# A change to a kernel

A Trainium2 kernel in raw Bass. Each change is traced through the code before it is run; then its result is given, and at the end why.

## The inputs

From the reference program:

~~~python
kernel_name = 'mk_flamingo_gated_d4_seqx_r4_d1a5c8'
~~~

The reference program's inputs, by name, type and shape:

~~~text
x: float32 [2, 1024, 256]
ctx_1024: float32 [2, 64, 256]
fside_BxS2_0: float32 [2, 64]
mask_BxSxS2_ik1: int32 [2, 1024, 64]
g_xattn: float32 [4]
g_ffn: float32 [4]
L0_xattn_Wq: float32 [256, 256]
L0_xattn_Wk: float32 [256, 256]
L0_xattn_Wv: float32 [256, 256]
L0_xattn_Wo: float32 [256, 256]
L0_ffn_Wg: float32 [8, 256]
L0_ffn_W1: float32 [8, 256, 1024]
L0_ffn_b1: float32 [8, 1024]
L0_ffn_W2: float32 [8, 1024, 256]
L0_ffn_b2: float32 [8, 256]
L1_xattn_Wq: float32 [256, 256]
L1_xattn_Wk: float32 [256, 256]
L1_xattn_Wv: float32 [256, 256]
L1_xattn_Wo: float32 [256, 256]
L1_ffn_ln1_w: float32 [256]
L1_ffn_ln2_w: float32 [256]
L1_ffn_Wq: float32 [256, 256]
L1_ffn_bq: float32 [256]
L1_ffn_Wk: float32 [256, 64]
L1_ffn_bk: float32 [64]
L1_ffn_Wv: float32 [256, 64]
L1_ffn_bv: float32 [64]
L1_ffn_qn_w: float32 [16]
L1_ffn_kn_w: float32 [16]
L1_ffn_Wg: float32 [16, 16]
L1_ffn_bg: float32 [16]
L1_ffn_Wo: float32 [256, 256]
L1_ffn_bo: float32 [256]
L1_ffn_Wr: float32 [256, 8]
L1_ffn_br: float32 [8]
L1_ffn_W1: float32 [8, 256, 1024]
L1_ffn_b1: float32 [8, 1024]
L1_ffn_W2: float32 [8, 512, 256]
L1_ffn_b2: float32 [8, 256]
L2_xattn_Wq: float32 [256, 256]
L2_xattn_bq: float32 [256]
L2_xattn_Wk: float32 [256, 256]
L2_xattn_bk: float32 [256]
L2_xattn_Wv: float32 [256, 256]
L2_xattn_bv: float32 [256]
L2_ffn_weight_q: int8 [256, 256]
L2_ffn_weight_scale: float32 [256]
L2_ffn_bias: float32 [256]
L3_xattn_ln_media_w: float32 [256]
L3_xattn_ln_media_b: float32 [256]
L3_xattn_ln_lat_w: float32 [256]
L3_xattn_ln_lat_b: float32 [256]
L3_xattn_Wq: float32 [256, 512]
L3_xattn_Wk: float32 [256, 512]
L3_xattn_Wv: float32 [256, 512]
L3_xattn_Wout: float32 [512, 256]
L3_ffn_gate_w: float32 [16, 256]
L3_ffn_w1: float32 [16, 128, 256]
L3_ffn_w2: float32 [16, 256, 128]
L3_ffn_sfc1: float32 [512, 256]
L3_ffn_sfc2: float32 [512, 256]
L3_ffn_sfc3: float32 [256, 512]
~~~

## The kernel

This version passes the check below. Parts that the changes do not touch are left out, as marked.

~~~python
from contextlib import ExitStack
import numpy as np
import concourse.bass as bass
from concourse import mybir
ALU = mybir.AluOpType
ACT = mybir.ActivationFunctionType
AX = mybir.AxisListType
F32 = mybir.dt.float32
BF16 = mybir.dt.bfloat16
I32 = mybir.dt.int32
U32 = mybir.dt.uint32
I8 = mybir.dt.int8
NT = 16
# ... lines 14 to 34 left out
class Engine:
    def __init__(self, sem):
        self.sem, self.n, self.queue, self.seen = sem, 0, [], {}
    def wait(self, *marks):
        for m in marks:
# ... lines 40 to 45 left out
            if self.seen.get(sem.name, 0) < v:
                self.seen[sem.name] = v
                self.queue.append(lambda e, sem=sem, v=v: e.wait_ge(sem, v))
    def op(self, fn, *marks):
        self.wait(*marks)
        self.n += 1
        self.queue.append(lambda e: fn(e).then_inc(self.sem, 1))
        return (self.sem, self.n)
    def step(self, fn, *marks):
        self.wait(*marks)
        self.queue.append(fn)
    def dma(self, lot, fn, *marks):
        self.wait(*marks)
        lot.n += 16
        self.queue.append(lambda e: fn(e).then_inc(lot.sem, 16))
# ... lines 61 to 64 left out
class Lot:
    def __init__(self, sem):
        self.sem, self.n = sem, 0
    def all(self):
        return (self.sem, self.n)
# ... lines 70 to 74 left out
def build(nc, d, out):
    with ExitStack() as ctx:
        arena = ctx.enter_context(nc.sbuf_tensor("arena", [128, 53200], F32))
# ... lines 78 to 84 left out
        PE, ACTE, DVE, POOL, SP = (Engine(sem(n)) for n in ("pe", "act", "dve", "pool", "sp"))
# ... lines 86 to 90 left out
        def view(off, *dims):
            n = int(np.prod(dims))
            v = arena[:, off:off + n]
            if len(dims) == 1:
                return v
            names = "abcdef"[:len(dims)]
            return v.rearrange(f"p ({' '.join(names)}) -> p {' '.join(names)}",
                               **{k: s for k, s in zip(names, dims)})
        X = view(0, NT, 256)
        XN = view(4096, NT, 256)
        oXT, oAW, oW, oR, oC = 8192, 12288, 16384, 32768, 49152
        XT = view(oXT, 2, 2048)
# ... lines 103 to 108 left out
        ST = view(oT, NT, 6)
# ... lines 110 to 114 left out
        TG = view(oT + 192, 8)
# ... lines 116 to 122 left out
        bank_free = [None] * 8
# ... lines 124 to 155 left out
                              *marks)
        for e_ in range(3):
            load_w0(e_)
        load_w0(3, l_z.all())
        DVE.wait(t_c)
        ACTE.wait(t_c)
        PE.wait(t_c)
        POOL.wait(t_c)
        t_tg = ACTE.op(lambda e: e.activation(TG, view(oS, 8), ACT.Tanh))
        t_idb = DVE.op(lambda e: e.tensor_copy(idb, ident))
        t_onb = DVE.op(lambda e: e.tensor_copy(onb, ones))
        DVE.wait(t_tg, t_onb, t_idb)
        PE.wait(t_onb)
        tX = list(t_x)
        def rstd(g, scale, eps, mark, src, dst):
# ... lines 171 to 182 stand in the diff
            def norm(g, m):
# ... lines 184 to 195 stand in the diff
                b = banks[i % len(banks)]
                pt = psum[:, b, :].rearrange("p (t k q) -> p t k q", t=2, k=2)
                fs = []
                for t in range(2):
                    for k in range(2):
                        fs.append(lambda e, t=t, k=k, i=i, pt=pt: e.transpose(
                            pt[:, t, k, :], src(2 * i + t)[:, 128 * k:128 * k + 128], ident))
                m = group(fs, marks[2 * i], marks[2 * i + 1], bank_free[b])
                ov = dst[:, :, 256 * i:256 * i + 256].rearrange("p k (t q) -> p t k q", t=2)
                if cols is None:
                    m = ACTE.op(lambda e, ov=ov, pt=pt: e.activation(ov, pt, ACT.Copy), m, war)
                else:
                    for k in range(2):
                        m2 = ACTE.op(lambda e, ov=ov, pt=pt, k=k: e.activation(
                            ov[:, :, k, :], pt[:, :, k, :], ACT.Identity, bias=cols[1][:, k:k + 1],
                            scale=cols[0][:, k:k + 1]), m, war)
                    m = m2
                bank_free[b] = m
                done += [m, m]
# ... lines 215 to 220 stand in the diff
        VS = view(oR + 6688, 2, 8, 34)
        KC = view(oR + 7232, 2, 128)
        MX = view(oR + 7488, 2, 16)
        SMX = view(oR + 7520, 8)
        SSM = view(oR + 7528, 8)
        SRC_ = view(oR + 7536, 8)
        RC = view(oR + 7544, 2, 16)
        def xattn(L, entry):
            gate = TG[:, L:L + 1]
            Wt = view(oAW + 2048 * (L % 2), 4, 2, 256)
            tw = t_aw[L]
            b_ = bank_free
            kp = psum[:, 0, 0:256]
            fs = [mm(kp[:, 128 * o:128 * o + 128], Wt[:, 1, k, 128 * o:128 * o + 128], ctxT[:, k, :], k == 0, k == 1)
                  for o in range(2) for k in range(2)]
# ... lines 236 to 249 left out
                        bc(cst("hm"), 2, 64), ALU.mult), mk)
            vp = psum[:, 1, :].rearrange("p (b n) -> p b n", b=2)
            fs = [mm(vp[64 * h:64 * h + 64, b, :], ctxT[:, k, 64 * b:64 * b + 64], Wt[:, 2, k, :], k == 0, k == 1)
                  for b in range(2) for h in range(2) for k in range(2)]
            m = group(fs, b_[1])
            mz = POOL.op(lambda e: e.memset(VP, 0.0), entry)
            for h in range(2):
                mo = POOL.op(lambda e, h=h: e.memset(VP[64 * h:64 * h + 64, :, :, 32 + h:33 + h], 1.0), mz)
            for h in range(2):
                for b in range(2):
                    ov = VP[64 * h:64 * h + 64, b, :, 16 * h:16 * h + 16]
                    iv = vp[64 * h:64 * h + 64, b, :].rearrange("p (q h c) -> p q h c", h=2, c=16)[:, :, h, :]
                    if L == 2:
                        bv = sml("bvb")[64 * h:64 * h + 64, :].rearrange("p (q h c) -> p q h c", h=2, c=16)[:, :, h, :]
                        t_v = DVE.op(lambda e, ov=ov, iv=iv, bv=bv: e.tensor_tensor(ov, iv, bv, ALU.add), m, mo)
# ... lines 265 to 271 stand in the diff
                for o in range(2):
                    b = 2 + (2 * c + o) % 4
                    m = group([mm(psum[:, b, :], Wt[:, 0, k, 128 * o:128 * o + 128], XT[:, k, 512 * c:512 * c + 512],
                                  k == 0, k == 1) for k in range(2)], tT[4 * c], tT[4 * c + 3], b_[b])
                    if L == 2:
                        m = ACTE.op(lambda e, b=b, o=o, c=c: e.activation(
                            qT[:, o, 512 * c:512 * c + 512], psum[:, b, :], ACT.Identity,
                            bias=sml("bqc")[:, o:o + 1]), m, entry)
                    else:
                        m = ACTE.op(lambda e, b=b, o=o, c=c: e.activation(
# ... lines 282 to 289 stand in the diff
                rc = RC[:, t % 2, :].rearrange("p (q h) -> p q h", h=2)
                m1 = DVE.op(lambda e: e.reciprocal(rc, pv[:, :, 32:34]), m)
                ov = ON[:, t % 2, :].rearrange("p (q h c) -> p q h c", q=8, h=2)
                m2 = DVE.op(lambda e: e.tensor_tensor(
                    ov, pv[:, :, 0:32].rearrange("p q (h c) -> p q h c", h=2), bc(rc, 3, 16), ALU.mult),
                    m1, marks.get(("tr", t - 2)))
                bank_free[bank] = m2
                return m2
            def tr_o(t, m):
                pt = psum[:, 7, 0:256].rearrange("p (k q) -> p k q", k=2)
                m = group([lambda e, k=k: e.transpose(pt[:, k, :], ON[:, t % 2, 128 * k:128 * k + 128], ident)
                           for k in range(2)], m, bank_free[7])
                marks["tr", t] = m
                m = ACTE.op(lambda e: e.activation(OT[:, t % 2, :, :], pt, ACT.Copy), m, marks.get(("wo", t - 2)))
                bank_free[7] = m
                return m
            def w_o(t, m, bank=7):
                po = psum[:, bank, 0:256]
# ... lines 308 to 316 stand in the diff
                    t_e = []
                    for q in range(8):
                        bk = 2 * (q % 2)
                        m = group([mm(psum[:, bk + c, :], KB[:, q // 4, b, 128 * (q % 4):128 * (q % 4) + 128],
                                      qT[:, q // 4, 1024 * b + 512 * c:1024 * b + 512 * c + 512], True, True)
                                   for c in range(2)], t_kb, t_q[4 * b:4 * b + 4], b_[bk], b_[bk + 1])
                        m1 = DVE.op(lambda e, q=q, bk=bk: e.tensor_reduce(
                            SMX[:, q:q + 1], psum[:, bk:bk + 2, :], AX.XY, ALU.max, negate=True), m)
                        m2 = ACTE.op(lambda e, q=q, bk=bk: e.activation(
                            ET[:, q, :].rearrange("p (a n) -> p a n", a=2), psum[:, bk:bk + 2, :], ACT.Exp,
                            bias=SMX[:, q:q + 1], accum_out=SSM[:, q:q + 1]), m1, marks.get(("pv", 7)), entry)
                        b_[bk] = b_[bk + 1] = m2
                        t_e.append(m2)
                    m = DVE.op(lambda e: e.reciprocal(SRC_, SSM), t_e[7])
                    m = DVE.op(lambda e, b=b: e.tensor_tensor(VS[:, b, :, :], VP[:, b, :, :], bc(SRC_, 2, 34), ALU.mult),
# ... lines 332 to 347 left out
            EV = view(oR + 12288, 2, 8, 128)
# ... lines 349 to 377 left out
            def turn(t):
                ms = []
                for h in range(2):
                    pt = psum[:, 4 + h, :].rearrange("p (q n) -> p q n", q=4)
                    m = group([lambda e, q=q, h=h, pt=pt: e.transpose(
                        pt[:, q, :], E[:, t % 2, 128 * (4 * h + q):128 * (4 * h + q) + 128], ident)
                        for q in range(4)], tE[t], bank_free[4 + h])
                    dst = EV[:, t % 2, 4 * h:4 * h + 4, :]
                    w = [m, marks.get(("pv", t - 2)), entry]
                    if h == 0:
                        m2 = ACTE.op(lambda e, dst=dst, pt=pt: e.activation(dst, pt, ACT.Copy), w)
                    else:
                        m2 = DVE.op(lambda e, dst=dst, pt=pt: e.tensor_copy(dst, pt), w)
                    bank_free[4 + h] = m2
                    ms.append(m2)
                marks["te", t] = m
                tEV[t] = ms
            def value(t):
                mp = group([mm(psum[:, 6, 34 * q:34 * q + 34], EV[:, t % 2, q, :], VP[:, t // 8, q, :], True, True)
                            for q in range(8)], tEV[t], t_v, mo, bank_free[6])
# ... lines 398 to 405 stand in the diff
            for i in range(NT + 5):
                if L == 1:
                    each(lambda t: w_o(t, to[t]), i - 5)
                each(mask_top, i - 1)
                each(turn, i - 2)
                each(score, i)
                if L == 1:
                    each(lambda t: to.__setitem__(t, tr_o(t, tn[t])), i - 4)
                each(weigh, i - 1)
                each(value, i - 3)
        def top(Lg, E, K, o, mark):
            LV = Lg
            OH = view(o, E, K * NT)
            EQ = view(o + 512, NT, E)
            ms = []
# ... lines 421 to 424 left out
            for k in range(K):
                m1 = DVE.op(lambda e, k=k: e.tensor_reduce(M_[:, k, :], LV, AX.X, ALU.max), m)
                m2 = DVE.op(lambda e, k=k: e.tensor_tensor(EQ, LV, bc(M_[:, k, :], 2, E), ALU.is_equal), m1)
# ... lines 428 to 436 left out
        def ranks(OH, E, KT, o, bank, mark):
# ... lines 438 to 442 left out
            R = psum[:, bank, 0:n]
            m = group([mm(R, cst("tri"), ohf, True, False), mm(R, ones, SC, False, True)], m, bank_free[bank])
            return R.rearrange("p (e k) -> p e k", e=E), SC.rearrange("p (e k) -> p e k", e=E), m
        def blocks(SC, E, KT, NB, o, bank, mark):
            TOT = psum[:, bank, 0:E]
            m = group([mm(TOT, ones, SC[:, :, KT - 1], True, True)], mark, bank_free[bank])
# ... lines 449 to 451 left out
            bank_free[bank] = m
# ... lines 453 to 463 left out
        def pick(R, OH, add, E, KT, o, dst, mark, sum_only=False):
# ... lines 465 to 470 left out
            return DVE.op(lambda e: e.tensor_reduce(dst, TMP.rearrange("p e k -> p k e"), AX.X, ALU.add), m)
        def scatter(buf, src, idx, k, lot_, marks, bound=None):
            for t in range(NT):
                POOL.dma(lot_, lambda e, t=t: e.indirect_dma_start(
                    buf, bass.IndirectOffsetOnAxis(idx[:, NT * k + t:NT * k + t + 1], 0), src(t), None,
                    bounds_check=bound if bound is not None else buf.shape[0] - 1, oob_is_err=False), marks[t])
        def gather(buf, idx, col, dst, lot_, *marks):
            return POOL.dma(lot_, lambda e: e.indirect_dma_start(
                dst, None, buf, bass.IndirectOffsetOnAxis(idx[:, col:col + 1], 0)), *marks)
        def logits(src, marks, w, E, bank):
            PL = psum[:, bank, 0:NT * E].rearrange("p (t e) -> p t e", t=NT)
            for t in range(NT):
                m = group([mm(PL[:, t, :], src[:, k, 128 * t:128 * t + 128], w[:, E * k:E * k + E], k == 0, k == 1)
                           for k in range(2)], marks[t], bank_free[bank] if t == 0 else None)
            return PL, m
# ... lines 486 to 492 stand in the diff
            Lg = view(o + 15880, NT, 8)
            m = DVE.op(lambda e: e.tensor_copy(Lg, PL), m, entry)
            bank_free[0] = m
            EX, SE, W12 = view(o + 16008, NT, 8), view(o + 16136, NT), view(o + 16152, 2, NT)
            M0 = view(o + 16184, NT)
            m0 = DVE.op(lambda e: e.tensor_reduce(M0, Lg, AX.X, ALU.max), m)
            m0 = DVE.op(lambda e: e.tensor_tensor(EX, Lg, bc(M0, 2, 8), ALU.subtract), m0)
            m0 = ACTE.op(lambda e: e.activation(EX, EX, ACT.Exp), m0)
            OH, M_, MI, m = top(Lg, 8, 2, o, m)
            R, SC, mr = ranks(OH, 8, 32, o, 1, m)
            POS, EO, IDF = view(o + 1376, 32), view(o + 1408, 32), view(o + 16200, 2, 32)
            m1 = pick(R, OH, None, 8, 32, o, POS, mr)
            bank_free[1] = m1
            m2 = DVE.op(lambda e: e.tensor_scalar(EO, MI.rearrange("p a b -> p (a b)"), -float(CAP), 8.0 * CAP,
                                                  ALU.mult, ALU.add), m1)
# ... lines 508 to 525 left out
            t_w = DVE.op(lambda e: e.scalar_tensor_tensor(
                out=W12, in0=W12, scalar=gate, in1=WI.rearrange("p (k t) -> p k t", k=2), op0=ALU.mult, op1=ALU.mult),
                m8)
            l_s = lot("ls")
            POOL.wait(t_is, l_z.all())
            for k in range(2):
                scatter(xb0, xn, IS, k, l_s, tN, bound=8 * CAP - 1)
# ... lines 533 to 536 left out
            B2 = view(oXT, 2, 256)
# ... lines 538 to 542 left out
            def load(e_):
                SP.dma(l_g[e_ % 2], lambda e: e.dma_start(
                    Xg[:, e_ % 2, 0:4, :], xb0[CAP * e_:CAP * e_ + 512, :].rearrange("(a p) n -> p a n", p=128)),
                    l_s.all(), tb.get(e_ - 2), m7, t_ig)
# ... lines 547 to 551 left out
            def turn(e_):
                xg, xt = Xg[:, e_ % 2], XgT[:, e_ % 2]
                last = []
                for k in range(2):
# ... lines 556 to 564 left out
                    last.append(m)
# ... lines 566 to 571 left out
                last.append(m)
                return last
            def up(e_, tx):
                w1 = view(oW + 4096 * (e_ % 4), 2, 1024)
                ms = []
                for f in range(8):
# ... lines 578 to 585 left out
                    ms.append(m2)
                t_w1[e_] = m
                return ms[-1]
            def down(e_, th):
                w2 = view(oW + 4096 * (e_ % 4) + 2048, 8, 256)
                for a in range(5):
# ... lines 592 to 598 left out
                    m2 = DVE.op(lambda e, n=n, bk=bk, s=s: e.tensor_tensor(
                        Y[0:n, s, :], psum[0:n, bk, 0:256], B2[0:n, e_ % 2, :], ALU.add), m, tb2[e_], ty.get(s))
                    bank_free[bk] = m2
                    ty[s] = SP.dma(l_y[s], lambda e, n=n, a=a, s=s: e.dma_start(
                        yb0[CAP * e_ + 128 * a:CAP * e_ + 128 * a + n, :], Y[0:n, s, :]), m2)
                ty["b2", e_] = m2
                t_w2[e_] = m
                if e_ + 4 < 8:
                    load_w0(e_ + 4, m)
            for e_ in range(2):
                load(e_)
                load_b(e_)
            tx = turn(0)
            for e_ in range(8):
                th = up(e_, tx)
                if e_ + 2 < 8:
                    load(e_ + 2)
                if e_ + 1 < 8:
                    tx = turn(e_ + 1)
                down(e_, th)
                if e_ + 2 < 8:
                    load_b(e_ + 2)
            G = view(oXT + 512, 8, 256)
            lg = [lot("lgg") for _ in range(8)]
            tr = {}
            POOL.wait(*[l.all() for l in l_y], t_ig, t_w2[7], ty["b2", 7])
            for t in range(NT):
                for k in range(2):
                    s = (2 * t + k) % 8
# ... lines 628 to 634 stand in the diff
            o = oR
            oA = oAW + 2048
            WQ, WO1, WG = view(oA, 2, 384), view(oA + 768, 4, 256), view(oA + 1792, 128)
            NBG, KW = view(oT + 200, 1), view(oT + 378, 16)
            lw = lot("lw1")
            SP.dma(lw, lambda e: e.dma_start(WQ, d["w1q"]), entry)
            SP.dma(lw, lambda e: e.dma_start(WG, d["w1g"]))
            t_wq = SP.dma(lw, lambda e: e.dma_start(WO1, d["w1o"]))
            for k in range(2):
                t_wqs = DVE.op(lambda e, k=k: e.tensor_scalar(WQ[:, k, :], WQ[:, k, :], sml("ln1c")[:, k:k + 1], None,
                                                              ALU.mult), t_wq)
            t_nbg = DVE.op(lambda e: e.tensor_scalar(NBG, sml("bgc"), -1.0, None, ALU.mult))
            m = DVE.op(lambda e: e.scalar_tensor_tensor(out=KW, in0=sml("qnb"), scalar=0.25, in1=sml("knb"),
                                                        op0=ALU.mult, op1=ALU.mult))
            t_kw = m
            m = DVE.op(lambda e: e.tensor_reduce(NBD, KW, AX.X, ALU.max, apply_absolute_value=True), m)
            t_nb = DVE.op(lambda e: e.tensor_scalar(NBD, NBD, -16.0, None, ALU.mult), m)
            QT = view(oW, 16384).bitcast(BF16).rearrange("p (h n) -> p h n", h=16)
            KT = view(o + 12288, 4096).bitcast(BF16).rearrange("p (h n) -> p h n", h=4)
            VX = view(o + 10752, NT, 4, 17)
            PT = view(o + 4608, 3, 4, 512)
            QKV = view(o, 2, 384)
            T1, T2 = view(o + 768, 2, 320), view(o + 1408, 2, 320)
            RO, SQ = view(o + 2048, 4, 320), view(o + 3328, 5, 320)
            MSH, RSH = view(o + 4928, 4, 20), view(o + 5008, 4, 20)
            QP = view(o + 5088, 2880).bitcast(BF16).rearrange("p (s h i c) -> p s h i c", s=3, h=20, i=6)
            PM = view(o + 7968, 320).bitcast(BF16).rearrange("p (s n) -> p s n", s=2)
# ... lines 662 to 668 stand in the diff
                for t in range(4 * g, 4 * g + 4):
                    m = sq_mark[t] = ACTE.op(lambda e, t=t: e.activation(SQ[:, 3 + t % 2, 0:256], xn(t), ACT.Square,
                                                                         accum_out=MS[:, t:t + 1]), tN[t], entry,
                                             sq_mark.get(t - 2))
                m = rstd(g, 1.0 / 256, 1e-6, m, MS, RS2)
                t_rs[4 * g:4 * g + 4] = [m] * 4
            tT = to_xt(xn, tN)
            st = {}
            t_qt = {}
            def mul_rope(t):
                s, b = t % 2, t % 2
                m = group([mm(psum[:, b, 0:384], XT[:, k, 128 * t:128 * t + 128], WQ[:, k, :], k == 0, k == 1)
                           for k in range(2)], tT[t], t_wqs, bank_free[b])
                m = DVE.op(lambda e: e.scalar_tensor_tensor(
                    out=QKV[:, s, :], in0=psum[:, b, 0:384], scalar=RS2[:, t:t + 1], in1=sml("bqkv"),
                    op0=ALU.mult, op1=ALU.add), m, t_rs[t], st.get(("t", t - 2)), entry)
# ... lines 685 to 691 left out
                m2 = DVE.op(lambda e: e.tensor_tensor(T2[:, s, :].rearrange("p (h c) -> p h c", c=8), x8,
# ... lines 693 to 721 left out
            def high(t):
                r3, l3, m3, qq, kk = parts(t)
                w = st.get(("tr", t - 3))
# ... lines 725 to 740 left out
            def low(t):
# ... lines 742 to 755 left out
                st["tr", t] = m
# ... lines 757 to 766 left out
            proj = [st["tr", z], st["l", z], st["pm", z], st["t", z], st["ro", z]]
            GOT = [view(oXT, 2, 2048), view(o, 2, 2048)]
            OE = view(o + 4096, 512)
# ... lines 770 to 773 left out
            def score(u):
# ... lines 775 to 779 left out
                for h in range(2):
# ... lines 781 to 794 left out
                    me.append(m)
# ... lines 796 to 828 left out
            for u in range(len(units) + 8):
# ... lines 830 to 832 left out
                if u in later:
                    later.pop(u)()
# ... lines 835 to 842 left out
            for g in range(4):
                for t in range(4 * g, 4 * g + 4):
# ... lines 845 to 847 left out
                    m = DVE.op(lambda e, t=t, bk=bk: e.tensor_tensor(xn(t), psum[:, bk, 0:256], xn(t), ALU.add), t_wo)
                    bank_free[bk] = m
                    tb_[t] = POOL.op(lambda e, t=t: e.tensor_tensor(xn(t), xn(t), sml("bob"), ALU.add), m)
                    m = sq_mark[t] = ACTE.op(lambda e, t=t: e.activation(
                        view(o + 12288 + 256 * (t % 2), 256), xn(t), ACT.Square, accum_out=MS[:, t:t + 1]), tb_[t],
                        sq_mark.get(t - 2, sq_mark[t + 14] if t < 2 else None))
                m = rstd(g, 1.0 / 256, 1e-6, m, MS, RS2)
                for t in range(4 * g, 4 * g + 4):
                    tH[t] = DVE.op(lambda e, t=t: e.tensor_scalar(H2[:, t, :], xn(t), RS2[:, t:t + 1], None, ALU.mult),
# ... lines 857 to 870 left out
            B1R = arena[0:3, oXT:oXT + 4096].bitcast(BF16).rearrange("p (e n) -> p e n", e=8)
# ... lines 872 to 886 left out
            SLOT, SLI = view(w + 2460, 16), view(w + 2476, 16).bitcast(U32)
# ... lines 888 to 895 left out
            l_s = lot("ls1")
            POOL.wait(t_sl, l_z.all())
            scatter(xb1, lambda t: H2[:, t, :], SLI, 0, l_s, tH)
# ... lines 899 to 906 left out
            def load(j):
                tg[j] = SP.dma(l_g[j % 2], lambda e: e.dma_start(XG[:, j % 2, :], xb1[128 * j:128 * j + 128, :]),
                               l_s.all(), tt.get(j - 2))
            def turn(j):
# ... lines 911 to 914 left out
                for k in range(2):
                    m2 = ACTE.op(lambda e, k=k: e.activation(XGT[:, j % 2, k, :], psum[:, 0, 128 * k:128 * k + 128],
                                                             ACT.Copy, scale=sml("ln2c")[:, k:k + 1]), m, tu.get(j - 2),
                                 l_s.all())
                bank_free[0] = m2
                tx[j] = m2
            def up(j):
# ... lines 922 to 927 left out
                for c in range(2):
                    fs.append(lambda e, c=c: e.matmul(
# ... lines 930 to 932 left out
                    for k in range(2):
                        fs.append(lambda e, c=c, k=k: e.matmul(
# ... lines 935 to 939 left out
                m = ACTE.op(lambda e: e.activation(SG[:, j % 2, :], psum[:, bk + 1, :], ACT.Sigmoid), tu[j], tac.get(j - 2),
                            l_s.all())
                bank_free[bk + 1] = m
                tac[j] = DVE.op(lambda e: e.tensor_tensor(AC[:, j % 2, :], psum[:, bk, :], SG[:, j % 2, :], ALU.mult),
                                m, tsg.get(j - 2), l_s.all())
                bank_free[bk] = tac[j]
            def down(j):
# ... lines 947 to 950 left out
                m = DVE.op(lambda e: e.tensor_copy(AT[:, j % 2, :, :].rearrange("p f n -> p (f n)"), psum[:, 5, :]),
                           m, tyo.get(j - 2), l_s.all())
# ... lines 953 to 957 left out
                for f in range(4):
                    fs.append(lambda e, f=f: e.matmul(
# ... lines 960 to 962 left out
                tyo[j] = group(fs, m, t_w2, bank_free[bk])
                m = ACTE.op(lambda e: e.activation(Y[:, j % 2, :], psum[:, bk, 0:256], ACT.Copy), tyo[j], ty.get(j - 2),
                            t_br, t_bh)
                bank_free[bk] = m
                ty[j] = SP.dma(l_y[j % 2], lambda e: e.dma_start(yb1[128 * j:128 * j + 128, :], Y[:, j % 2, :]), m)
            load(0)
            load(1)
            turn(0)
            for j in range(NB1 + 1):
                if j < NB1:
                    up(j)
                if j + 1 < NB1:
                    turn(j + 1)
                if j + 2 < NB1:
                    load(j + 2)
                if j >= 1:
                    down(j - 1)
            load_w3(tu[NB1 - 1])
            G = view(oXT, 8, 256)
            lg = [lot("lgg") for _ in range(8)]
            tr = {}
            POOL.wait(*[l.all() for l in l_y], tu[NB1 - 1])
            for t in range(NT):
# ... lines 986 to 993 stand in the diff
            W8, WB = view(o, 128).bitcast(I32), view(o + 128, 2, 128).bitcast(BF16)
            l_q = lot("lq")
            m = SP.dma(l_q, lambda e: e.dma_start(W8, d["q8"]), entry)
            t_wb = DVE.op(lambda e: e.tensor_copy(WB, view(o, 2, 64).bitcast(I8)), m)
            AMX, XSC, INV = view(o + 512, NT), view(o + 528, NT), view(o + 544, NT)
            Q1, QH = view(o + 1024, 2, 4, 256), view(o + 3072, 1024).bitcast(BF16).rearrange("p (s n) -> p s n", s=2)
# ... lines 1000 to 1006 stand in the diff
                q1 = Q1[:, s].rearrange("p t n -> p (t n)")
                m = DVE.op(lambda e: e.tensor_reduce(AMX[:, c], XN[:, c, :], AX.X, ALU.max, apply_absolute_value=True),
                           tN[4 * g:4 * g + 4], entry)
                m = DVE.op(lambda e: e.tensor_scalar(XSC[:, c], AMX[:, c], 1e-6, 1.0 / 127, ALU.max, ALU.mult), m)
                m = DVE.op(lambda e: e.reciprocal(INV[:, c], XSC[:, c]), m)
                for i in range(4):
                    t = 4 * g + i
                    m1 = DVE.op(lambda e, t=t, i=i: e.tensor_scalar(Q1[:, s, i, :], xn(t), INV[:, t:t + 1], MAG, ALU.mult,
                                                                    ALU.add), m, st.get(("q", g - 2)))
                m = DVE.op(lambda e: e.tensor_scalar(q1, q1, MAG, -128.0, ALU.subtract, ALU.max), m1)
                st["q", g] = DVE.op(lambda e: e.tensor_scalar(QH[:, s, :], q1, 127.0, None, ALU.min),
                                    m, st.get(("t", 4 * g - 5)))
            def turn(t):
                g, i, s = t // 4, t % 4, t % 2
                pb = psum[:, s, 0:128].bitcast(BF16)
                m = group([lambda e, k=k: e.transpose(pb[:, 128 * k:128 * k + 128],
                                                      QH[:, g % 2, 256 * i + 128 * k:256 * i + 128 * k + 128], idb)
                           for k in range(2)], st["q", g], bank_free[s])
                st["t", t] = m
                bank_free[s] = st["e", t] = ACTE.op(lambda e: e.activation(
                    QTT[:, t % 4, :, :].rearrange("p k n -> p (k n)"), pb, ACT.Copy), m, st.get(("m", t - 4)), entry)
            def product(t):
                po = psum[:, 2 + t % 4, 0:256]
                m = group([mm(po, QTT[:, t % 4, k, :], WB[:, k, :], k == 0, k == 1) for k in range(2)],
                          st["e", t], t_wb, bank_free[2 + t % 4])
                st["m", t] = m
                bank_free[2 + t % 4] = m = DVE.op(lambda e: e.scalar_tensor_tensor(
                    out=V[:, t % 4, :], in0=po, scalar=XSC[:, t:t + 1], in1=sml("wsb"), op0=ALU.mult, op1=ALU.mult),
# ... lines 1035 to 1042 stand in the diff
                    quantise(i // 4 + 1)
                for f, lag in ((turn, 0), (product, 2), (add, 4)):
                    if 0 <= i - lag < NT:
                        f(i - lag)
        def xattn3(entry):
            gate = TG[:, 3:4]
            o = oR
            WQ, WK, WV = view(oW, 2, 512), view(oW + 1024, 2, 512), view(oW + 2048, 2, 512)
            WO3 = view(oW + 3072, 4, 256)
            QT, KT = view(o, 4, 1024), view(o + 4096, 4, 1088)
            V = view(o + 8448, 9, 512)
            P = view(o + 13056, 3, 1088)
            CN = view(o + 13056, 256)
            PTT = [[view(oW + 4096 + 2048 * (2 * i + g), 4, 512) for g in range(2)] + [view(4096 + 2048 + 512 * i, 1, 512)]
                   for i in range(3)]
            CS, CT = view(4096, 4, 512), view(4096 + 3584, 2, 128)
            OE, ON, OTT = view(oAW, 4, 512), view(oAW + 2048, 2, 512), view(oAW + 3072, 4, 128)
# ... lines 1060 to 1075 stand in the diff
                                                           bias=sml("mbc")[:, k:k + 1], scale=sml("mwc")[:, k:k + 1]),
                               m_c, entry, tT[15])
            bank_free[0] = t_ct
            marks = {}
            ring = [0]
            side = [0]
            def evac(dst, src, *ms):
                side[0] += 1
                if side[0] % 2:
                    return ACTE.op(lambda e: e.activation(dst, src, ACT.Copy), *ms)
                return DVE.op(lambda e: e.tensor_copy(dst, src), *ms)
            for b in range(2):
                prev = marks.get("pv_all")
                t_q, t_k, t_v = [], [], []
                def project(fs, dst, n_rows, n, lst, *ms):
                    bk = ring[0] % 6
                    ring[0] += 1
                    m = group([f(psum[0:n_rows, bk, 0:n]) for f in fs], *ms, bank_free[bk])
                    bank_free[bk] = evac(dst, psum[0:n_rows, bk, 0:n], m, prev, entry)
                    lst.append(bank_free[bk])
                tm = [tT[8 * b + i] for i in range(8)]
                for w, dst, lst in ((WQ, QT, t_q), (WK, KT, t_k)):
                    for c in range(2):
                        for h in range(4):
                            project([lambda p, k=k, w=w, h=h, c=c: mm(
                                p, w[:, k, 128 * h:128 * h + 128],
                                XT[:, k, 1024 * b + 512 * c:1024 * b + 512 * c + 512], k == 0, k == 1) for k in range(2)],
                                dst[:, h, 512 * c:512 * c + 512], 128, 512, lst, t_w3a, tm)
# ... lines 1104 to 1146 left out
                def weigh(u):
# ... lines 1148 to 1151 left out
                    m2 = ACTE.op(lambda e: e.activation(P[:, u % 3, 0:1024], sv, ACT.Exp, bias=nm,
                                                        scale=0.125, accum_out=SM[:, g, h:h + 1]),
                                 marks["nm", u], marks.get(("tr", u - 3)))
# ... lines 1155 to 1158 left out
                def turn(u, gs):
                    n, t4 = u // 4, u % 4
                    ms = marks.setdefault(("pt", n), [])
                    for g in gs:
# ... lines 1163 to 1170 left out
                        dst = PTT[n % 3][g][0:rows, :, 128 * t4:128 * t4 + 128]
                        src = psum[0:rows, bk, 0:128 * (i1 - i0)].rearrange("p (i n) -> p i n", n=128)
                        w = [m, marks.get(("pv", n - 3))]
                        if g == 0:
                            m2 = ACTE.op(lambda e, dst=dst, src=src: e.activation(dst, src, ACT.Copy), w)
                        else:
                            m2 = DVE.op(lambda e, dst=dst, src=src: e.tensor_copy(dst, src), w)
                        bank_free[bk] = m2
                        ms.append(m2)
                    marks["tr", u] = m
                def value(n, i0, i1):
                    h, qc = n % 8, n // 8
                    fs = []
                    for i in range(i0, i1):
                        k = 128 if i < 8 else 64
                        for a in range(2):
                            fs.append(mm(psum[64 * a:64 * a + 64, 6, :], V[0:k, i, 64 * (h + a):64 * (h + a) + 64],
# ... lines 1188 to 1198 left out
                def out_1(t):
# ... lines 1200 to 1204 left out
                    bank_free[7] = marks["on", t] = DVE.op(lambda e: e.tensor_tensor(
                        ON[:, t % 2, :].rearrange("p (h c) -> p h c", h=8),
                        psum[:, 7, :].rearrange("p (h c) -> p h c", h=8),
                        bc(si, 2, 64), ALU.mult), m, marks["ri", t // 4], marks.get(("t2", t - 2)))
                def out_2(t):
                    m = group([lambda e, k=k: e.transpose(psum[:, 7, 128 * k:128 * k + 128],
                                                          ON[:, t % 2, 128 * k:128 * k + 128], ident) for k in range(4)],
# ... lines 1212 to 1215 left out
                def out_3(t):
# ... lines 1217 to 1220 left out
                    bank_free[7] = tX[g] = DVE.op(lambda e: e.scalar_tensor_tensor(
                        out=xs(g), in0=psum[:, 7, 0:256], scalar=gate, in1=xs(g), op0=ALU.mult, op1=ALU.add), m)
                plan = {}
                for n in range(0, 16, 2):
                    for j, (i0, i1) in enumerate(((0, 2), (2, 4), (4, 6), (6, 9))):
                        plan.setdefault(4 * n + 10 + j, []).append((1, value, n, i0, i1))
                for qc in range(2):
                    for t in range(4):
                        i = 32 * qc + 24 + 15 + t
                        for j, f in enumerate((out_1, out_2, out_3)):
                            plan.setdefault(i + j, []).append(((0, 2, 1)[j], f, 4 * qc + t))
                for t in range(4):
                    context(t)
                    plan.setdefault(30 + t, []).append((2, context, 4 + t))
# ... lines 1235 to 1240 left out
                            if p[0] == place:
                                p[1](*p[2:])
                        if 2 <= u < 66 and place < 2:
                            turn(u - 2, ((0, 1), (2,))[place])
                        if place == 0 and 1 <= u < 65:
                            weigh(u - 1)
                        if place == 1 and u < 64:
                            score(u)
                marks = {"pv_all": marks["pv_all"], "wo": marks["wo"], ("t1", -1): marks["t1", 7],
                         ("t2", -1): marks["t2", 7], ("t2", -2): marks["t2", 6]}
            load_w3b(marks["pv_all"])
        def ffn3(entry):
            gate = TG[:, 7:8]
            o = oR
            w1 = view(oW + 4096, 16, 2, 128)
# ... lines 1256 to 1262 stand in the diff
            w = o + 8192
            Lg = view(w + 3200, NT, 16)
            m = DVE.op(lambda e: e.tensor_copy(Lg, PL), m, entry)
            bank_free[0] = m
            OH, M_, MI, m = top(Lg, 16, 2, w, m)
            GW = view(oT + 378, 16)
            W12 = view(w + 3456, 2, NT)
            m1 = DVE.op(lambda e: e.tensor_tensor(GW, M_[:, 1, :], M_[:, 0, :], ALU.subtract), m)
            m1 = ACTE.op(lambda e: e.activation(GW, GW, ACT.Exp), m1)
            R, SC, mr = ranks(OH, 16, 32, w, 1, m)
            m2 = DVE.op(lambda e: e.tensor_scalar(W12[:, 0, :], GW, 1.0, None, ALU.add), m1)
            m2 = DVE.op(lambda e: e.reciprocal(W12[:, 0, :], W12[:, 0, :]), m2)
            m2 = DVE.op(lambda e: e.tensor_scalar(W12[:, 0, :], W12[:, 0, :], gate, None, ALU.mult), m2)
            t_w = DVE.op(lambda e: e.tensor_tensor(W12[:, 1, :], W12[:, 0, :], GW, ALU.mult), m2)
            start, t_st, t_er = blocks(SC, 16, 32, NB3, w, 2, mr)
            SLOT, SLI = view(w + 3488, 32), view(w + 3520, 32).bitcast(U32)
# ... lines 1279 to 1281 left out
            l_s = lot("ls3")
            POOL.wait(t_sl, l_z.all())
            for k in range(2):
                scatter(xb3, xn, SLI, k, l_s, tN)
# ... lines 1286 to 1289 left out
            for c in range(4):
                for f in range(4):
                    b1, b2 = 2 * (n % 2) + 2, 2 * (n % 2) + 3
                    s = n % 2
                    m1 = group([mm(psum[:, b1, :], F1[:, k, 128 * f:128 * f + 128], XT[:, k, 512 * c:512 * c + 512],
                                   k == 0, k == 1) for k in range(2)], l_w4.all(), tT[4 * c], tT[4 * c + 3], bank_free[b1])
# ... lines 1296 to 1309 left out
                for t in range(4 * c, 4 * c + 4):
# ... lines 1311 to 1313 left out
                    tX[t] = bank_free[bk] = DVE.op(lambda e, t=t, bk=bk: e.scalar_tensor_tensor(
                        out=xs(t), in0=psum[:, bk, 0:256], scalar=gate, in1=xs(t), op0=ALU.mult, op1=ALU.add), m)
# ... lines 1316 to 1322 left out
            def load(j):
                tg[j] = SP.dma(l_g[j % 3], lambda e: e.dma_start(XG[:, j % 3, :], xb3[128 * j:128 * j + 128, :]),
                               l_s.all(), tt.get(j - 3), entry)
# ... lines 1326 to 1378 left out
            G = view(oXT, 8, 256)
            lg = [lot("lgg") for _ in range(8)]
            tr = {}
            POOL.wait(*[l.all() for l in l_y], t_w)
            for t in range(NT):
                for k in range(2):
                    s = (2 * t + k) % 8
                    mg = gather(yb3, SLI, NT * k + t, G[:, s, :], lg[s], tr.get(2 * t + k - 8))
                    tX[t] = tr[2 * t + k] = DVE.op(lambda e, t=t, k=k, s=s: e.scalar_tensor_tensor(
                        out=xs(t), in0=G[:, s, :], scalar=W12[:, k, t:t + 1], in1=xs(t), op0=ALU.mult, op1=ALU.add),
                        mg, t_w, tX[t])
# ... lines 1390 to 1392 left out
        def load_w1u(marks):
# ... lines 1394 to 1396 left out
            t_wu.append(m)
        def load_w3(mark):
            t_w3a.append(SP.dma(l_w3, lambda e: e.dma_start(view(oW, 4096), d["w3a"]), mark))
        def load_w3b(mark):
            n = 3072
            SP.dma(l_w4, lambda e: e.dma_start(view(oW + 12288, n), d["w3b"][:, 8192:8192 + n]), mark)
            t_w3b.append(SP.dma(l_w5, lambda e: e.dma_start(view(oW + 4096, 8192), d["w3b"][:, 0:8192])))
        if STAGES >= 1:
            xattn(0, None)
        if STAGES >= 2:
            t_dn = ffn0(tX[15])
            t_aw[2] = load_aw(2, t_dn[3])
        if STAGES >= 3:
            xattn(1, tX[15])
        if STAGES >= 4:
            ffn1(tX[15])
        if STAGES >= 5:
            xattn(2, tX[15])
        if STAGES >= 6:
            ffn2(tX[15])
        if STAGES >= 7:
            xattn3(tX[15])
        if STAGES >= 8:
            ffn3(tX[15])
        l_o = lot("lo")
        for t in range(NT):
            SP.dma(l_o, lambda e, t=t: e.dma_start(out[:, t, :], xs(t)), tX[t])
        SP.wait(l_o.all())
# ... lines 1425 to 1464 left out
def lay_out(i):
# ... lines 1466 to 1472 left out
    def att(L):
        w = [f(f"L{L}_xattn_W{n}").T for n in "qkv"]
        w.append(f(f"L{L}_xattn_Wo").T if L < 2 else w[0])
# ... lines 1476 to 1546 left out
~~~

## The check

Each version is built for the chip and then run in the instruction-level simulator with its race detector on. The run must end, and the outputs must be finite and agree with the reference within bounds. A version can fail by a data race, a semaphore race, a deadlock, NaN or inf, wrong values, a read of memory that it has not written, or a refusal by the build. The simulator fills memory that was never written with NaN and refuses most reads of bytes that still belong to an earlier tile.

## Change 1, to the kernel above

~~~diff
--- before.py
+++ after.py
@@ -171,12 +171,11 @@
             s = slice(4 * g, 4 * g + 4)
             m = POOL.op(lambda e: e.tensor_scalar(VE[:, s], src[:, s], scale, eps, ALU.mult, ALU.add), mark)
             return POOL.op(lambda e: e.tensor_tensor(dst[:, s], VE[:, s], cst("nhalf")[:, s], ALU.pow), m)
-        def layernorm(src, dst, marks, eps=1e-5, war=None):
-            done = [None] * NT
+        def layernorm(src, dst, marks, eps=1e-5):
+            done, held = [None] * NT, []
             def stats(g):
-                m = None
                 for t in range(4 * g, 4 * g + 4):
-                    m = DVE.op(lambda e, t=t: e.bn_stats(ST[:, t, :], src(t)), marks[t], war)
+                    m = DVE.op(lambda e, t=t: e.bn_stats(ST[:, t, :], src(t)), marks[t])
                 for t in range(4 * g, 4 * g + 4):
                     k = DVE.op(lambda e, t=t: e.bn_aggr(MV[:, t, :], ST[:, t, :]), m)
                 return rstd(g, 1.0, eps, k, MV[:, :, 1], RS)
@@ -184,12 +183,22 @@
                 for t in range(4 * g, 4 * g + 4):
                     done[t] = DVE.op(lambda e, t=t: e.tensor_scalar(
                         dst(t), src(t), MV[:, t, 0:1], RS[:, t:t + 1], ALU.subtract, ALU.mult), m)
-            m = stats(0)
-            for g in range(4):
-                nxt = stats(g + 1) if g < 3 else None
-                norm(g, m)
-                m = nxt
-            return done
+            def feed(t):
+                m = stats(t // 4) if t % 4 == 3 else None
+                if held and t % 4 in (1, 3):
+                    norm(*held.pop())
+                if m:
+                    held.append((t // 4, m))
+            def finish():
+                while held:
+                    norm(*held.pop())
+                return done
+            return feed, finish
+        def layernorm_all(src, dst, marks):
+            feed, finish = layernorm(src, dst, marks)
+            for t in range(NT):
+                feed(t)
+            return finish()
         def to_xt(src, marks, banks=(6, 7), cols=None, war=None, dst=XT):
             done = []
             for i in range(NT // 2):
@@ -215,6 +224,17 @@
             return done
         xn = lambda t: XN[:, t, :]
         xs = lambda t: X[:, t, :]
+        ahead = []
+        def put_x(t, m):
+            tX[t] = m
+            ahead[-1][0](t)
+        def normed():
+            done = ahead[-1][1]()
+            ahead.append(layernorm(xs, xn, tX))
+            return done
+        ahead.append(layernorm(xs, xn, tX))
+        for t in range(NT):
+            ahead[-1][0](t)
         qT = view(oR, 2, 2048)
         KB = view(oR + 4096, 2, 2, 512)
         VP = view(oR + 6144, 2, 8, 34)
@@ -265,7 +285,7 @@
                     else:
                         t_v = DVE.op(lambda e, ov=ov, iv=iv: e.tensor_copy(ov, iv), m, mo)
             b_[1] = t_v
-            tN = layernorm(xs, xn, tX)
+            tN = normed()
             tT = to_xt(xn, tN)
             t_q = []
             for c in range(4):
@@ -282,8 +302,8 @@
                             qT[:, o, 512 * c:512 * c + 512], psum[:, b, :], ACT.Copy), m, entry)
                     b_[b] = m
                     t_q.append(m)
-            ON = view(4096, 2, 256)
-            OT = view(4096 + 512, 2, 2, 128)
+            ON = view(oXT, 2, 256)
+            OT = view(oXT + 512, 2, 2, 128)
             marks = {}
             def normalise(t, bank, m):
                 pv = psum[:, bank, 0:272].rearrange("p (q n) -> p q n", q=8)
@@ -308,9 +328,9 @@
                 m = group([mm(po, OT[:, t % 2, k, :], Wt[:, 3, k, :], k == 0, k == 1) for k in range(2)],
                           m, bank_free[bank])
                 marks["wo", t] = m
-                tX[t] = DVE.op(lambda e: e.scalar_tensor_tensor(out=xs(t), in0=po, scalar=gate, in1=xs(t),
-                                                                op0=ALU.mult, op1=ALU.add), m)
-                bank_free[bank] = tX[t]
+                bank_free[bank] = DVE.op(lambda e: e.scalar_tensor_tensor(out=xs(t), in0=po, scalar=gate, in1=xs(t),
+                                                                          op0=ALU.mult, op1=ALU.add), m, tX[t])
+                put_x(t, bank_free[bank])
             if L == 0:
                 ET = view(oR + 8192, 8, 1024)
                 for b in range(2):
@@ -398,8 +418,9 @@
                 marks["pv", t] = mp
                 tn[t] = normalise(t, 6, mp)
                 if L == 2:
-                    tX[t] = marks["tr", t] = DVE.op(lambda e: e.scalar_tensor_tensor(
+                    marks["tr", t] = DVE.op(lambda e: e.scalar_tensor_tensor(
                         out=xs(t), in0=ON[:, t % 2, :], scalar=gate, in1=xs(t), op0=ALU.mult, op1=ALU.add), tn[t])
+                    put_x(t, marks["tr", t])
             def each(f, t):
                 if 0 <= t < NT:
                     f(t)
@@ -486,7 +507,7 @@
         def ffn0(entry):
             gate = TG[:, 4:5]
             o = oR
-            tN = layernorm(xs, xn, tX)
+            tN = normed()
             tT = to_xt(xn, tN)
             PL, m = logits(XT, tT, sml("wg0"), 8, 0)
             Lg = view(o + 1440, NT, 8).rearrange("p t e -> p t e")
@@ -628,7 +649,8 @@
                     mg = gather(yb0, IG, NT * k + t, G[:, s, :], lg[s], tr.get(2 * t + k - 8))
                     tX[t] = tr[2 * t + k] = DVE.op(lambda e, t=t, k=k, s=s: e.scalar_tensor_tensor(
                         out=xs(t), in0=G[:, s, :], scalar=W12[:, k, t:t + 1], in1=xs(t), op0=ALU.mult, op1=ALU.add),
-                        mg, t_w, tX[t])
+                        mg, t_w, tX[t], l_s.all())
+                put_x(t, tX[t])
             return [t_w2[4 + c] for c in range(4)]
         def ffn1(entry):
             gate = TG[:, 5:6]
@@ -662,7 +684,7 @@
             t_vo = POOL.op(lambda e: e.memset(view(o + 10752, 1104), 0.0), entry)
             t_vo = POOL.op(lambda e: e.memset(VX[:, :, :, 16:17], 1.0), t_vo)
             va = lambda t, r: view(o + 10752 + 68 * t + 17 * r, 32)
-            tN = layernorm(xs, xn, tX)
+            tN = normed()
             t_rs = [None] * NT
             sq_mark = {}
             for g in range(4):
@@ -986,8 +1008,9 @@
                 s = t % 8
                 mg = gather(yb1, SLI, t, G[:, s, :], lg[s], tr.get(t - 8))
                 m = DVE.op(lambda e, t=t, s=s: e.tensor_tensor(G[:, s, :], G[:, s, :], xn(t), ALU.add), mg, tb_[t])
-                tX[t] = tr[t] = DVE.op(lambda e, t=t, s=s: e.scalar_tensor_tensor(
+                tr[t] = DVE.op(lambda e, t=t, s=s: e.scalar_tensor_tensor(
                     out=xs(t), in0=G[:, s, :], scalar=gate, in1=xs(t), op0=ALU.mult, op1=ALU.add), m)
+                put_x(t, tr[t])
         def ffn2(entry):
             gate = TG[:, 6:7]
             o = oR
@@ -1000,7 +1023,7 @@
             QTT = view(o + 4096, 4, 128).bitcast(BF16).rearrange("p s (k n) -> p s k n", k=2)
             V = view(o + 4608, 4, 256)
             MAG = 12582912.0
-            tN = layernorm(xs, xn, tX)
+            tN = normed()
             st = {}
             def quantise(g):
                 c, s = slice(4 * g, 4 * g + 4), g % 2
@@ -1035,8 +1058,9 @@
                     m, st.get(("x", t - 4)))
                 st["b", t] = POOL.op(lambda e: e.tensor_tensor(V[:, t % 4, :], V[:, t % 4, :], sml("q8b"), ALU.add), m)
             def add(t):
-                st["x", t] = tX[t] = DVE.op(lambda e: e.scalar_tensor_tensor(
+                st["x", t] = DVE.op(lambda e: e.scalar_tensor_tensor(
                     out=xs(t), in0=V[:, t % 4, :], scalar=gate, in1=xs(t), op0=ALU.mult, op1=ALU.add), st["b", t])
+                put_x(t, st["x", t])
             quantise(0)
             for i in range(NT + 4):
                 if i % 4 == 0 and i + 4 < NT:
@@ -1060,16 +1084,16 @@
             MXC, NM, SM, SC_ = (view(oAW + 3584 + 128 * i, NT, 8) for i in range(4))
             N8 = view(oT + 200, 1)
             t_n8 = POOL.op(lambda e: e.memset(N8, -0.125), entry)
+            tN = normed()
             l_cx = lot("lcx")
             m = SP.dma(l_cx, lambda e: e.dma_start(CN, d["ctx"]), entry)
-            m = DVE.op(lambda e: e.bn_stats(ST[:, 0, :], CN), m)
+            m = DVE.op(lambda e: e.bn_stats(ST[:, 0, :], CN), m, tN[15])
             m = DVE.op(lambda e: e.bn_aggr(MV[:, 0, :], ST[:, 0, :]), m)
             m = rstd(0, 1.0, 1e-5, m, MV[:, :, 1], RS)
             m = DVE.op(lambda e: e.tensor_scalar(CN, CN, MV[:, 0, 0:1], RS[:, 0:1], ALU.subtract, ALU.mult), m)
             m_c = group([lambda e, k=k: e.transpose(psum[:, 0, 128 * k:128 * k + 128], CN[:, 128 * k:128 * k + 128], ident)
                        for k in range(2)], m, bank_free[0])
-            tN = layernorm(xs, xn, tX)
-            tN = layernorm(xn, xn, tN)
+            tN = layernorm_all(xn, xn, tN)
             tT = to_xt(xn, tN, cols=(sml("lwc"), sml("lbc")))
             for k in range(2):
                 t_ct = ACTE.op(lambda e, k=k: e.activation(CT[:, k, :], psum[:, 0, 128 * k:128 * k + 128], ACT.Identity,
@@ -1256,7 +1280,7 @@
             w2 = view(oW + 8192, 16, 256)
             F1, F2 = view(oW + 12288, 2, 512), view(oW + 13312, 2, 512)
             F3 = view(oW + 14336, 4, 256)
-            tN = layernorm(xs, xn, tX)
+            tN = layernorm_all(xs, xn, tX)
             tT = to_xt(xn, tN)
             PL, m = logits(XT, tT, sml("wg3"), 16, 0)
             HS = view(o, 4, 2048)
~~~

### Trace

1. The diff, hunk by hunk.
- `layernorm` loses `war` and becomes a `feed`/`finish` pair over ST, MV, VE and RS. `layernorm_all` wraps it.
- `ahead`, `put_x` and `normed` are added, and all 16 tiles are fed once at setup.
- `xattn` takes `normed()`. ON and OT move from 4096 (XN) to oXT = 8192.
- `w_o` gains the mark `tX[t]` and calls `put_x`. The L == 2 update calls `put_x`.
- `ffn0` takes `normed()`; its combine gains `l_s.all()` and `put_x`.
- `ffn1` and `ffn2` take `normed()` and call `put_x` in the last update.
- `xattn3` calls `normed()` before the context norm, which gains `tN[15]`; the second norm uses `layernorm_all`.
- `ffn3` uses `layernorm_all`.

2. The feed by hand. At t=3, `stats(0)` runs, `held` is empty, and (0,m) is appended. At t=5 it is popped and `norm(0)` runs. t=7 gives stats(1), t=9 norm(1), t=11 stats(2), t=13 norm(2), t=15 stats(3). `finish` runs norm(3). Every group is normed once, and `held` never carries two entries. `tX` is one list mutated in place, so `marks[t]` reads the mark that `put_x` has just stored.

3. Does a later `put_x` find the right object? `normed` finishes `ahead[-1]` and then appends a new pair. Phases that call it are xattn(0), ffn0, xattn(1), ffn1, xattn(2), ffn2, xattn3. Each of the first six then feeds t = 0..15 (`each(..., i - 5)` for L=1, `value` for L=2, `for t in range(NT)` in the combines, `add(i-4)` in ffn2). The L=0 calls of `w_o` are left out. xattn3 writes `tX[g]` directly and feeds nothing; ffn3 makes its own full pass. No stale norm is consumed.

4. Are the shared statistics safe? `rstd` on POOL writes RS[:, s] after the mark of `bn_aggr`. That DVE count lies above the earlier DVE norms that read RS, and one cumulative DVE semaphore covers them. MV and ST are written only by DVE, and norm(3) precedes any new `bn_aggr`. `bn_aggr` waits for the last `bn_stats`, and norm waits for POOL. In xattn3 the context's `rstd(0,…)` overwrites RS[:, 0:4] after norm(3) was emitted, and `tN[15]` orders `bn_stats` on ST and MV. The second norm's rstd waits for a `bn_aggr` behind the CN `tensor_scalar`. These dependencies are explicit waits, as needed since the Trainium skill's VectorE page says DRAIN does not make a same-engine read-after-write safe.

5. Early writes of XN in the attentions: at t=5 of `w_o`, norm(0) writes xn(0..3). The XN readers are the `to_xt` transposes on PE. PE then ran the q projection, scores and w_o matmuls before the DVE update, which waits for `m` from w_o. Matmuls complete in program order, so the transposes are done. The old ON/OT at 4096..5120 would have collided with these writes; they have left XN.

6. ON at 8192..8704 and OT at 8704..9216 lie in XT[:, 0, 0:1024]. XT's readers are the q matmuls, all emitted on PE before any score. `normalise` waits for the pv group, later on PE, so the first ON write follows them. OT is written by ACT after a later PE mark. Shapes are the same as before.

7. Can the next phase's XT write overtake ON/OT? After xattn(0) and xattn(1), `to_xt` transposes follow w_o(15) in the PE queue, and ACT writes XT only after their mark. After xattn(2) the next phase ffn2 does not write XT. xattn3's write follows a complete first norm. Closed.

8. ffn0 combine: the scatters read xn(t) by DMA. norm(0) would overwrite xn(0..3). The update carries `mg, t_w, tX[t], l_s.all()`; all 32 scatters are counted in `l_s` by then, so DVE has waited before the first norm. Y stores are covered by POOL's wait on `l_y` before the first gather.

9. ffn1 combine: xn is the residual, read by `G + xn(t)`. At t=5 norm(0) writes xn(0..3), whose readings at t=0..3 precede it on DVE; norm(1) at t=9 writes 4..7. The scatter source is H2. In ffn2, quantise(1) is emitted at i=0, (2) at i=4, (3) at i=8, while norm(0) comes at i=9 and norm(1) at i=13. Every read of XN precedes its overwrite.

10. A sharper question: `tN[0]` now exists in mid-combine. In ffn0, G is 8704..10752, and slot 6 is 10240..10496, exactly XT[:, 1, 0:256]. At t=15, k=0, the slot is 30 % 8 = 6, still gathered and read. xattn(1)'s first `to_xt` has marks tN[0], tN[1] (from t=5), `bank_free` and `war=None`. Nothing in those marks waits for t=15. PE could transpose early; the write is on ACT. A wait on `entry` = tX[15] earlier in the ACT queue would close it, since `Engine.wait` stays in the queue. The K evacuation, lines 236 to 249, stands before `to_xt` and feeds KC and KB in oR; whether ACT performs it with `entry` is left out. The printed DVE line multiplies by `hm` after a mark `mk`, which shows a separate step before it. The printed q evacuations on ACT do carry `entry`, but come after `to_xt`.

11. The same hazard for xattn(2): ffn1's G is 8192..10240, and XT[:, 0, 0:256] is slot 0, used at t=8. Slots 1 to 7 are the XT columns 256..2047, slot 7 last read at t=15. The same hidden K evacuation decides. The printed lines neither prove the overlap unordered nor close it.

12. POOL and progress: rstd(0) in a combine waits for bn_aggr after t=3, which needs gathers already emitted ahead of it. Every mark refers to an operation already emitted, so no cycle exists. `tr[t]` and `st["x", t]` keep their names and values. `put_x` in ffn0 reassigns tX[t] to itself after k=1.

13. Setup: norms 0..2 write XN before xattn(0). The loads of X are awaited through `marks[t]`, and `cst("nhalf")` through `POOL.wait(t_c)`. `load_w0(3, l_z.all())` suggests that the zero source sits in weight slot 3, not in XN, though its allocation is left out. In xattn3, CT in XN is written after `tT[15]`.

14. Weighing: statistics, values, ordering on XN and the moved ON/OT all close. The riskiest new access is ACT's first XT write of xattn(1) and xattn(2) against G still in use. It depends on an ACT wait for `entry` in the left-out K evacuation, which the KC buffer in reused oR makes plausible. The forecast is a pass, with a data race as the main alternative.

Verdict before the run: it passes the check (chance of passing: 74 in 100).

### Result

The version failed with a data race.

~~~text
RaceCondition: Single-core race (core 0)
WRITE(arena) without proper synchronization with prior op WRITE(arena) that updates lgg38 to 32, but this WRITE only waited on lgg38 >= 16. The prior op is SDMA packets on SWDGE queue 0 (qPoolDynamic) engines 0,1,2,3,4,5,6,7,8,9,10,11,12,13,14,15 (#46 on engine 0).
Prior Instruction I-18356 :  PL DMACopy out=[dt.float32@arena_set+10240:[[53200, 128], [1, 256]]] in=[dt.float32@yb0_set:[[256, 4304], [1, 256]], dt.uint32@arena_set+48975:[[53200, 128], [1, 1]], R[Pool_last_index_18354]] queue=qPoolDynamic mode=Copy oob_is_err=True cce_op=AluOpType.bypass single_packet=False ant_dge_precooked=False  update:S[lgg38]+=16
Current Instruction I-11592 : ACT Activation wait:S[pe1]>=238 out=[dt.float32@arena_set+8192:[[53200, 128], [128, 2], [2048, 2], [1, 128]]] in=[dt.float32@psum_set+3072:[[4096, 128], [1, 512]], 0, 1, 0] func=ActivationFunctionType.Copy  update:S[act2]++1
~~~

## Trying a fix

Step 10 found it: the write at 8192 is xattn(1)'s first ACT copy into XT, and the DMACopy at 10240 is a slot 6 gather, whose lgg38 count 32 means t=7. `to_xt` lacks `entry`; the same call in xattn(2) meets step 11.

~~~diff
--- before.py
+++ after.py
@@ -287,5 +287,5 @@
             b_[1] = t_v
             tN = normed()
-            tT = to_xt(xn, tN)
+            tT = to_xt(xn, tN, war=entry)
             t_q = []
             for c in range(4):
~~~

`entry` is `tX[15]`, the last DVE update; DVE has by then waited for every gather, so both G buffers are finished when ACT writes XT. Layer 0 passes `None`, already the default. The wait refers to an emitted operation, so it adds no cycle and no space. What remains is a fault hidden behind this one, in left-out uses of XN or of the statistics buffers; the printed ones appear ordered. Chance of passing: 85 in 100.

The patched version passed the check.

The run confirms that waiting for `entry` before ACT's XT copies removes the reported race; nothing was run on a chip. It cures the fault and keeps the early norms. It gives up the overlap of those ACT copies with the combine's tail; the PE transposes may still start early, as far as banks 6 and 7 allow. The same edit orders xattn(2) against ffn1's G, which no run tested alone.

## Why change 1 failed

A mark proves only what was ordered before it. The rule is the checker's, and the Trainium skill's DMA page agrees: only the full completion semaphore shows that data has landed. In the earlier kernel the whole layernorm stood after the last combine in DVE's queue, so every `tN` implied that all gathers had been consumed. A chip is exposed too (not run): a gather can overwrite fresh XT, or ACT can overwrite rows that DVE has yet to add.

The trace in hindsight. Step 10 reached the fault and left it open, as it hung on whether an unseen K evacuation makes ACT wait for `entry`. Step 14 took that wait as plausible and forecast a pass, and there the trace went wrong. The printed lines gave no such wait before the write: `to_xt(xn, tN)` passed no `war`, and the q evacuations with `entry` come later. The message shows that ACT had not learnt of `tX[15]`.

Step 10 looked at slot 6's last use, at t=15. The nearer one at t=7 already lies beyond the norm at t=5, and it is the one reported. Step 11's hazard in ffn1 has the same form: slot 0 of `G = view(oXT, 8, 256)` is refilled at t=8, after that norm. No run reported it, and the patched version orders it with the same argument.

To carry over. When a producer is moved ahead into an earlier phase's loop, list every buffer of that phase that the consumer's outputs overlay, and check that a wait or a chain of waits and queue order still puts the consumer's writes after that buffer's last use. Where that order would rest on lines that are not shown, treat it as open. The old order may have rested solely on the producer standing after the loop.
